# A change to a kernel

A Trainium2 kernel in Tile for eight cores. Each change is traced through the code before it is run; then its result is given, and at the end why.

## The inputs

From the reference program:

~~~python
kernel_name = 'mk_decoder_postln_d1_seqx_r8_a50914'
~~~

The reference program's inputs, by name, type and shape, before any split over the cores:

~~~text
x: bfloat16 [32, 128, 128]
ctx_1024: bfloat16 [32, 128, 128]
L0_attn_W_q: bfloat16 [128, 128]
L0_attn_W_k: bfloat16 [128, 128]
L0_attn_W_v: bfloat16 [128, 128]
L0_attn_W_o: bfloat16 [128, 128]
L0_attn_W_down_kv: bfloat16 [128, 32]
L0_attn_W_up_k: bfloat16 [32, 128]
L0_attn_W_up_v: bfloat16 [32, 128]
L0_xattn_Wv: bfloat16 [128, 128]
L0_xattn_bv: bfloat16 [128]
L0_xattn_Wo: bfloat16 [128, 128]
L0_xattn_bo: bfloat16 [128]
L0_ffn_ln_g: bfloat16 [128]
L0_ffn_ln_b: bfloat16 [128]
L0_ffn_router_w: bfloat16 [128, 8]
L0_ffn_eg: bfloat16 [8, 128]
L0_ffn_eb: bfloat16 [8, 128]
L0_ffn_W1: bfloat16 [8, 128, 512]
L0_ffn_b1: bfloat16 [8, 512]
L0_ffn_W2: bfloat16 [8, 128, 512]
L0_ffn_b2: bfloat16 [8, 512]
L0_ffn_Wo: bfloat16 [8, 512, 128]
L0_ffn_bo: bfloat16 [8, 128]
~~~

## The kernel

This version passes the check below. Parts that the changes do not touch are left out, as marked.

~~~python
import contextlib
import numpy as np
from concourse import mybir, bass, dve_ops
F32 = mybir.dt.float32
BF = mybir.dt.bfloat16
FH = mybir.dt.float16
I32 = mybir.dt.int32
U32 = mybir.dt.uint32
ALU = mybir.AluOpType
AF = mybir.ActivationFunctionType
AX = mybir.AxisListType
ET = mybir.EngineType
NOVT = 4
NOVB = 2 * NOVT
W0, W1_, W2_, W3_, W4, W5, W6, W7, W8, W9, W10 = (0, 0, 0, 0, 0, 0, 0, 0, 0, 0, 0)
def input_shard_spec():
    m = ("core_a", "core_b", "hbm")
    return {"x": (m, None, None), "ctx_1024": (m, None, None)}
def _pack(parts):
    off, cols, o = {}, [], 0
    for n, a in parts:
        a = np.asarray(a)
        full = np.zeros((128, a.shape[1]), a.dtype)
        full[: a.shape[0]] = a
        off[n] = (o, o + a.shape[1])
        cols.append(full)
        o += a.shape[1]
    return off, np.ascontiguousarray(np.concatenate(cols, axis=1))
# ... lines 29 to 77 left out
def kernel(tc, ins, outs):
    nc = tc.nc
    A = lambda n: ins["L0_attn_" + n]
    X = lambda n: ins["L0_xattn_" + n]
# ... lines 82 to 84 left out
    V = nc.vector
    PO = nc.gpsimd
    tt, ts, stt = V.tensor_tensor, V.tensor_scalar, V.scalar_tensor_tensor
    act = nc.scalar.activation
    SC = float(1.0 / np.sqrt(128.0))
    def mmx(out, lhsT, rhs, start, stop, **k):
        mm(out, lhsT=lhsT, rhs=rhs, start=start, stop=stop, skip_group_check=True, **k)
    def bc(ap, shape):
        return ap.to_broadcast(shape)
    def row(ap):
        return ap.rearrange("p (o t) -> p o t", o=1)
    with tc.sbuf_pool(name="sb", bufs=1) as P1, tc.sbuf_pool(name="sb2", bufs=3) as P2, contextlib.ExitStack() as ctx_stack:
        def sb(shape, dt, name):
            return P1.tile(shape, dt, name=name)
        def rot(shape, dt, name):
            return P2.tile(shape, dt, name=name)
# ... lines 101 to 110 left out
        def K(n, r0=0, r1=128):
            t, a, b = ctab[n]
            return t[r0:r1, a:b]
# ... lines 114 to 124 left out
        PO.affine_select(out=identh[:], in_=onesm[:], pattern=[[-1, 128]], compare_op=ALU.is_equal, fill=0.0, base=0, channel_multiplier=1)
        S, C, G_ = nc.sync.dma_start, nc.scalar.dma_start, PO.dma_start
# ... lines 127 to 170 left out
        PO_ = ctx_stack.enter_context(tc.psum_pool(name="po", bufs=1))
        PM = ctx_stack.enter_context(tc.psum_pool(name="pm", bufs=1))
        ps_stack = ctx_stack.enter_context(contextlib.ExitStack())
        PP = ps_stack.enter_context(tc.psum_pool(name="ps", bufs=1))
        def psum(shape, dt=F32):
            return PM.tile(shape, dt, name="m", bufs=3)
        late = []
        def sbank(k):
            return late[0].tile([128, 512], F32, name="x", bufs=4) if late else PP.tile([128, 512], F32, name=f"s{k}", bufs=2)
        with tc.manual_schedule():
            def warm(n, dst, start=False, w=None):
                w = w or dst.shape[-1]
                for _ in range(n):
                    mmx(dst[:, 0:w], wt[:, 0:128], wt[:, 0:w], start, False)
# ... lines 185 to 187 left out
            ST = sb([128, 256], BF, "ST")
# ... lines 189 to 196 left out
            MT = sb([64, 128], FH, "MT")
            V.tensor_copy(out=MT[:], in_=mt_ps[:])
            tt(out=MT[32:64, :], in0=mt_ps[32:64, :], in1=MT[32:64, :], op=ALU.subtract)
            xT = sb([128, 512], BF, "xT")
            act(out=xT[:], in_=xT_ps[:], func=AF.Copy)
            ak_ps = psum([128, 128])
# ... lines 203 to 214 left out
            for bh in range(2):
                sl = slice(256 * bh, 256 * bh + 256)
                act(out=kT[:, sl], in_=k_ps[bh][:, 0:256], func=AF.Copy)
                for j in range(4):
                    (V if bh == 0 else PO).tensor_scalar(out=km[:, j, sl], in0=kT[:, sl], scalar1=K("mask")[:, j:j + 1], scalar2=None, op0=ALU.mult)
                if bh == 0:
                    act(out=qx[:, :, :, 0, :], in_=qv, func=AF.Copy)
# ... lines 222 to 226 left out
            wx_ps = PO_.tile([128, 4, 128], F32, name="o", bufs=1)
# ... lines 228 to 232 left out
            vv = v_ps[:].rearrange("p b (h d) -> p b h d", h=16)
            act(out=vx[:, :, :, 0, 0:8], in_=vv, func=AF.Copy, scale=K("mAB")[:, 0:1])
            act(out=WoX[:], in_=wx_ps[:], func=AF.Copy)
            x1 = sb([128, 4, 128], F32, "x1"); x1h = sb([128, 4, 128], FH, "x1h")
            bl = sb([128, 4, 8, 2, 1], F32, "bl")
            mv1 = sb([128, 4, 2], F32, "mv1"); lv1 = sb([128, 4], F32, "lv1"); rs1 = sb([128, 4], F32, "rs1"); nm1 = sb([128, 4], F32, "nm1")
            def score_ops(n, k):
                bp, g = units[n]
                s2 = sbank(k)
                ops = []
                for j in range(4):
                    for b in range(2):
                        for h in range(2):
                            bb = 2 * bp + b
                            ops.append((s2[64 * h:64 * h + 64, :].rearrange("p (b j t) -> p b j t", b=2, j=4)[:, b, j, :],
                                        km[32 * g:32 * g + 32, j, bb * 128 + 64 * h:bb * 128 + 64 * h + 64],
                                        qx[32 * g:32 * g + 32, bb, h, k, :], j == 0 and b == 0, j == 3 and b == 1, (32 * g, 64 * h)))
                return s2, ops
            def scores(a, b):
                sa, oa = score_ops(a, 1) if a is not None and a < 8 else (None, [])
                sb_, ob_ = score_ops(b, 0) if b < 8 else (None, [])
                seq = []
                for i in range(8):
# ... lines 256 to 262 left out
                if oa:
                    pr = P2.tile([128, 2, 2, 4, 64], FH, name="pr", bufs=4)
                    act(out=pr[:, 1].rearrange("p b j t -> p (b j t)"), in_=sa[:], func=AF.Exp, scale=K("scol"))
                    act(out=pr[:, 0].rearrange("p b j t -> p (b j t)"), in_=sds[a][:], func=AF.Exp, scale=SC)
                    prs[a] = pr
            sds, prs = {}, {}
            units = [(bp, g) for bp in range(2) for g in range(4)]
            def pv(bp, g, pr, o_ps):
                for b in range(2):
                    for jj in range(2):
                        pair = 2 * g + jj
                        for k in range(2):
                            for hp in range(2):
                                oo = o_ps[64 * hp:64 * hp + 64, b, pair]
                                mmx(oo if k == 0 else oo[:, ::-1, :], pr[:, k, b, 2 * jj + hp, :],
                                    vx[:, 2 * bp + b, 2 * pair + hp].rearrange("p a c -> p (a c)"),
                                    g == 0 and b == 0 and jj == 0 and k == 0, g == 3 and b == 1 and jj == 1 and k == 1, tile_position=(0, 64 * hp))
            z1t, oTt, ont = {}, {}, {}
            def fin_a(bp, o_ps):
                bs = slice(2 * bp, 2 * bp + 2)
                o_v = o_ps[:, 0:288].rearrange("p (b a h d) -> p b a h d", b=2, a=8, h=2)
                V.reciprocal(out=bl[:, bs], in_=o_v[:, :, :, :, 8:9])
                on = rot([128, 32, 8], FH, "on")
                tt(out=on[:], in0=o_v.rearrange("p b a h d -> p (b a h) d")[:, :, 0:8], in1=bc(bl[:, bs].rearrange("p b a h o -> p (b a h) o"), [128, 32, 8]), op=ALU.mult)
                ont[bp] = on
            def fin_z(bp, za, zb):
                z1t[bp] = [za[:, 0:128], zb[:, 0:128] if zb is not None else za[:, 128:256]]
                for b in range(2):
                    mmx(z1t[bp][b], xT[:, (2 * bp + b) * 128:(2 * bp + b + 1) * 128], ident, b == 0 or zb is not None, False)
            def fin_b(bp):
                on = ont[bp]
                oT_ps = psum([128, 2, 128], FH)
                for b in range(2):
                    nc.tensor.transpose(oT_ps[:, b, :], on[:, 16 * b:16 * b + 16].rearrange("p a b -> p (a b)"), ident)
                oT = rot([128, 2, 128], FH, "oT")
                if bp == 0:
                    V.tensor_copy(out=oT[:], in_=oT_ps[:])
                else:
                    act(out=oT[:], in_=oT_ps[:], func=AF.Copy)
                oTt[bp] = oT
            def fin_c(bp):
                z1, oT = z1t[bp], oTt[bp]
                bs = slice(2 * bp, 2 * bp + 2)
                for b in range(2):
                    for hp in range(2):
                        for half in range(2):
                            mmx(z1[b][64 * half:64 * half + 64, :], oT[:, b, 64 * hp:64 * hp + 64], WoX[:, 2 * half + hp, :], False, hp == 1, tile_position=(0, 64 * half))
            def fin_s(bp):
                z1 = z1t[bp]
                bs = slice(2 * bp, 2 * bp + 2)
                s6 = [rot([128, 6], F32, f"bnst{b}") for b in range(2)]
                for b in range(2):
                    V.bn_stats(out=s6[b][:], in_=z1[b])
                for b in range(2):
                    V.bn_aggr(out=mv1[:, 2 * bp + b, :], in_=s6[b][:])
                act(out=lv1[:, bs], in_=mv1[:, bs, 1], func=AF.Ln, bias=epst[:, 0:1])
                act(out=rs1[:, bs], in_=lv1[:, bs], func=AF.Exp, scale=-0.5)
            def fin_d(bp):
                z1 = z1t[bp]
                bs = slice(2 * bp, 2 * bp + 2)
                b0 = 2 * bp
                stt(out=nm1[:, bs], in0=mv1[:, bs, 0], scalar=-1.0, in1=rs1[:, bs], op0=ALU.mult, op1=ALU.mult)
                def on_v(dst, b):
                    ts(out=dst[:, b0 + b, :], in0=z1[b], scalar1=mv1[:, b0 + b, 0:1], scalar2=rs1[:, b0 + b:b0 + b + 1], op0=ALU.subtract, op1=ALU.mult)
                def on_a(dst, b):
                    act(out=dst[:, b0 + b, :], in_=z1[b], func=AF.Identity, scale=rs1[:, b0 + b:b0 + b + 1], bias=nm1[:, b0 + b:b0 + b + 1])
                on = on_v if bp else on_a
                on(x1h, 0)
                on(x1h, 1)
                fx[bp] = on_a
            fx = {}
            def fin_x(bp):
                fx[bp](x1, 0)
                fx[bp](x1, 1)
# ... lines 337 to 339 left out
            def xat_a(bp):
                b0 = 2 * bp
                g_ps = psum([128, 2, 32])
                for b in range(2):
                    for g in range(4):
                        mmx(g_ps[32 * g:32 * g + 32, b, :], x1h[:, b0 + b, 32 * g:32 * g + 32], ct[:, b0 + b, 32 * g:32 * g + 32], b == 0, b == 1, tile_position=(0, 32 * g))
                gps[bp] = g_ps
            gps = {}
            def xat_g(bp):
                b0 = 2 * bp
                g_ps = gps[bp]
                bs = slice(b0, b0 + 2)
                stt(out=gm[:, bs, :], in0=g_ps[:], scalar=SC, in1=bc(row(K("neg")), [128, 2, 32]), op0=ALU.mult, op1=ALU.add)
                V.tensor_reduce(out=nmx[:, bs], in_=gm[:, bs, :], axis=AX.X, op=ALU.max, negate=True)
            def xat_e(bp):
                b0 = 2 * bp
                for b in range(b0, b0 + 2):
                    act(out=pe[:, b, :], in_=gm[:, b, :], func=AF.Exp, bias=nmx[:, b:b + 1], accum_out=sm[:, b:b + 1])
            def xat_b(bp):
                b0 = 2 * bp
                bs = slice(b0, b0 + 2)
                V.reciprocal(out=rsm[:, bs, 0], in_=sm[:, bs])
                tt(out=bd[:, bs, :], in0=pe[:, bs, :], in1=bc(rsm[:, bs], [128, 2, 32]), op=ALU.mult)
                o1_ps = psum([128, 256])
                for b in range(2):
                    for g in range(4):
                        mmx(o1_ps[32 * g:32 * g + 32, b * 128:(b + 1) * 128], bd[32 * g:32 * g + 32, b0 + b, :],
                            vpT[32 * g:32 * g + 32, (b0 + b) * 128:(b0 + b + 1) * 128], b == 0, b == 1, tile_position=(32 * g, 32 * g))
                o1t[bp] = o1_ps
            o1t = {}
            def xat_c(bp):
                V.tensor_copy(out=o1[:, 256 * bp:256 * bp + 256], in_=o1t[bp][:])
            colf = sb([128, 3], F32, "colf"); rwf = sb([128, 8], F32, "rwf"); GCr = sb([128, 136], F32, "GCr"); rl = sb([128, 8], FH, "rl")
            PO.tensor_copy(out=colf[:], in_=cols[:])
            PO.tensor_copy(out=rwf[:], in_=rw[:])
            PO.tensor_scalar(out=GCr[:, 128:136], in0=rwf[:], scalar1=colf[:, 1:2], scalar2=None, op0=ALU.mult)
            PO.tensor_scalar(out=GCr[:, 0:128], in0=K("cent"), scalar1=colf[:, 1:2], scalar2=None, op0=ALU.mult)
            wT = sb([128, 2, 128], BF, "wT"); cT = sb([128, 512], BF, "cT"); vpT = sb([128, 512], FH, "vpT")
            GC = sb([128, 264], FH, "GC"); brow = sb([128, 8], F32, "brow"); egT = sb([128, 6, 8], F32, "egT"); B2x = sb([128, 8, 4, 128], BF, "B2x")
            rh = GC[:, 128:136]
            gcp = []
            def prep(n):
# ... lines 382 to 390 left out
                if n == 2:
                    vp_ps = psum([128, 512])
                    mmx(vp_ps[:], wT[:, 0, :], cT[:], True, True)
                    ts(out=vpT[:], in0=vp_ps[:], scalar1=colf[:, 0:1], scalar2=None, op0=ALU.add)
                if n == 3:
                    gc_ps = psum([128, 272])
# ... lines 397 to 412 left out
                if n in (4, 5):
                    for e in range(4 * (n - 4), 4 * (n - 4) + 4):
                        PO.tensor_copy(out=B2x[:, e], in_=bc(egT[:, 2:6, e:e + 1], [128, 4, 128]))
            scores(None, 0)
            scores(0, 1)
            ts(out=vx[:, :, :, 1, 0:8], in0=vv, scalar1=K("mAB")[:, 1:2], scalar2=None, op0=ALU.mult)
            scores(1, 2)
            z2s = sb([128, 4, 128], F32, "z2s")
            mv2 = sb([128, 4, 2], F32, "mv2"); lv2 = sb([128, 2, 4], F32, "lv2"); rs3 = sb([128, 4], F32, "rs3"); rs2 = sb([128, 4], F32, "rs2")
            sd3 = sb([128, 4], F32, "sd3"); eq3 = sb([128, 4], F32, "eq3")
            nTh = sb([128, 512], FH, "nTh"); nTl = sb([128, 512], FH, "nTl"); dg = sb([128, 4, 128], FH, "dg")
            vs = sb([128, 4], F32, "vs"); junk = sb([128, 4, 128], FH, "junk"); vt = sb([128, 4], F32, "vt")
            x2 = sb([128, 4, 128], F32, "x2")
            m8 = sb([128, 4, 8], F32, "m8"); i8 = sb([128, 4, 8], U32, "i8"); lg = sb([128, 4, 8], F32, "lg")
            z2, xct, nTt, lgt = {}, {}, {}, {}
            def z_in(bp):
                z2[bp] = sbank(bp) if bp else sbank(0)
                mmx(z2[bp][:, 0:256], K("row0"), bc(row(bor[:]), [128, 2, 128]), True, False)
            def z_a(bp):
                for b in range(2):
                    mmx(z2[bp][:, b * 128:b * 128 + 128], o1[:, (2 * bp + b) * 128:(2 * bp + b + 1) * 128], wT[:, 1, :], False, b == 1)
            def z_e(bp):
                tt(out=z2s[:, 2 * bp:2 * bp + 2, :], in0=z2[bp][:, 0:256].rearrange("p (b d) -> p b d", b=2), in1=x1[:, 2 * bp:2 * bp + 2, :], op=ALU.add)
            def z_t(bp):
                nT_ps = psum([128, 256])
                for b in range(2):
                    nc.tensor.transpose(nT_ps[:, b * 128:(b + 1) * 128], z2s[:, 2 * bp + b, :], K("identf"))
                nTt[bp] = nT_ps
            def z_s(bp):
                s6 = [rot([128, 6], F32, f"bnst{b}") for b in range(2)]
                for b in range(2):
                    V.bn_stats(out=s6[b][:], in_=z2s[:, 2 * bp + b, :])
                for b in range(2):
                    V.bn_aggr(out=mv2[:, 2 * bp + b, :], in_=s6[b][:])
            def z_b(bp):
                sl = slice(256 * bp, 256 * bp + 256)
                bs = slice(2 * bp, 2 * bp + 2)
                act(out=nTh[:, sl], in_=nTt[bp][:], func=AF.Copy)
                tt(out=nTl[:, sl], in0=nTt[bp][:], in1=nTh[:, sl], op=ALU.subtract)
                act(out=lv2[:, 0, bs], in_=mv2[:, bs, 1], func=AF.Ln, bias=epst[:, 1:2], scale=1.0 + 1e-5)
                act(out=sd3[:, bs], in_=lv2[:, 0, bs], func=AF.Exp, scale=0.5)
                act(out=rs3[:, bs], in_=lv2[:, 0, bs], func=AF.Exp, scale=-0.5)
                for b in range(2 * bp, 2 * bp + 2):
                    act(out=dg[:, b, :], in_=ident, func=AF.Copy, scale=sd3[:, b:b + 1])
            def z_x2(bp):
                bs = slice(2 * bp, 2 * bp + 2)
                act(out=lv2[:, 1, bs], in_=mv2[:, bs, 1], func=AF.Ln, bias=epst[:, 0:1])
                act(out=rs2[:, bs], in_=lv2[:, 1, bs], func=AF.Exp, scale=-0.5)
                PO.tensor_scalar(out=eq3[:, bs], in0=mv2[:, bs, 1], scalar1=1e-5, scalar2=1e-10, op0=ALU.mult, op1=ALU.add)
                for b in range(2 * bp, 2 * bp + 2):
                    PO.tensor_scalar(out=x2[:, b, :], in0=z2s[:, b, :], scalar1=mv2[:, b, 0:1], scalar2=rs2[:, b:b + 1], op0=ALU.subtract, op1=ALU.mult)
            def z_b2(bp):
                lg_ps = psum([128, 2, 8])
                lgt[bp] = lg_ps
                xct[bp] = sbank(bp)
                xc_ps = xct[bp][:, 0:256].rearrange("p (b d) -> p b d", b=2)
                for b in range(2):
                    nh = nTh[:, (2 * bp + b) * 128:(2 * bp + b + 1) * 128]
                    mmx(lg_ps[:, b, :], nh, rh, b == 0, False)
                    mmx(lg_ps[:, b, :], nh, rl[:], False, False)
                    mmx(xc_ps[:, b, :], nh, GC[:, 0:128], b == 0, False)
                for b in range(2):
                    mmx(lg_ps[:, b, :], nTl[:, (2 * bp + b) * 128:(2 * bp + b + 1) * 128], rh, False, b == 1)
            def z_b3(bp):
                xc_ps = xct[bp][:, 0:256].rearrange("p (b d) -> p b d", b=2)
                for b in range(2):
                    mmx(xc_ps[:, b, :], dg[:, 2 * bp + b, :], GC[:, 136:264], False, b == 1)
            def z_c(bp):
                xc_ps = xct[bp][:, 0:256].rearrange("p (b d) -> p b d", b=2)
                for b in range(2 * bp, 2 * bp + 2):
                    act(out=junk[:, b, :], in_=xc_ps[:, b % 2, :], func=AF.Square, accum_out=vs[:, b:b + 1])
            def z_r(bp):
                for b in range(2):
                    bb = 2 * bp + b
                    stt(out=lg[:, bb, :], in0=lgt[bp][:, b, :], scalar=rs3[:, bb:bb + 1], in1=brow[:], op0=ALU.mult, op1=ALU.add)
                for b in range(2 * bp, 2 * bp + 2):
                    V.max(out=m8[:, b, :], in_=lg[:, b, :])
                for b in range(2 * bp, 2 * bp + 2):
                    V.max_index(out=i8[:, b, :], in_max=m8[:, b, :], in_values=lg[:, b, :])
            def acc_init(bp, js=range(4)):
                for j in js:
                    for b in (2 * bp, 2 * bp + 1):
                        mmx(acc[32 * b:32 * b + 32, j, :], K("identf")[:, j::4], x2[:, b, :], j == 0, False, tile_position=(0, 32 * b))
            for n in range(8):
# ... lines 497 to 499 left out
                if g == 0:
                    o_ps = sbank(0) if bp else PO_.tile([128, 512], F32, name="o", bufs=1)
# ... lines 502 to 513 left out
                if n == 4:
                    scores(7, 8)
                    fin_z(0, PO_.tile([128, 512], F32, name="o", bufs=1), None)
# ... lines 517 to 549 left out
            z_b(0)
            z_x2(0)
            z_b2(0)
            z_t(1)
            z_s(1)
            z_b3(0)
            z_r(0)
            z_b(1)
            z_c(0)
            z_b2(1)
            z_b3(1)
            acc = PO_.tile([128, 4, 128], F32, name="o", bufs=1)
            acc_init(0, (0, 1))
            z_r(1)
            z_c(1)
            dl = sb([128, 4], F32, "dl"); ex = sb([128, 4], F32, "ex")
            idf = sb([128, 4, 2], F32, "idf")
            oh = sb([128, 4, 2, 8], FH, "oh")
            def top2():
                V.tensor_copy(out=idf[:], in_=i8[:, :, 0:2])
                tt(out=dl[:], in0=m8[:, :, 1], in1=m8[:, :, 0], op=ALU.subtract)
                tt(out=oh[:].rearrange("p a b c -> p (a b) c"), in0=bc(row(K("iota8")), [128, 8, 8]),
                   in1=bc(idf[:].rearrange("p a (b o) -> p (a b) o", o=1), [128, 8, 8]), op=ALU.is_equal)
            def top2b():
                act(out=ex[:], in_=dl[:], func=AF.Exp)
            top2()
            top2b()
            z_x2(1)
            M = sb([128, 4, 8], FH, "M")
            tt(out=M[:], in0=oh[:, :, 0, :], in1=oh[:, :, 1, :], op=ALU.add)
            R_b = psum([128, 512])
            R_ps = R_b[:, 0:40].rearrange("p (a b) -> p a b", b=8)
            mmx(R_ps[:, 0:4, :].rearrange("p j e -> p (j e)"), K("tri"), M[:].rearrange("p j e -> p (j e)"), True, False)
            for j in range(3):
                mmx(R_ps[:, j + 1:4, :], K("ones"), bc(M[:, j:j + 1, :], [128, 3 - j, 8]), False, False)
            V.tensor_copy(out=Mp[:, :, 0:8], in_=M[:])
            for j in range(4):
                mmx(R_ps[:, 4, 0:1], Mp[:, j], K("ones")[:, 0:1], False, j == 3)
            acc_init(0, (2, 3))
            warm(7, sbank(0), True, 128)
            e1 = sb([128, 4], F32, "e1"); g12 = sb([128, 4, 2], F32, "g12"); r4 = sb([128, 4], F32, "r4")
            lv4 = sb([128, 4], F32, "lv4"); dum = sb([128, 4], F32, "dum")
            xh = sb([128, 4, 128], BF, "xh")
            g12h = sb([128, 4, 2], FH, "g12h")
            ge = sb([128, 4, 2, 8], FH, "ge"); gate = sb([128, 4, 8], FH, "gate")
            def gates_lead():
                stt(out=vt[:], in0=vs[:], scalar=1.0 / 128, in1=eq3[:], op0=ALU.mult, op1=ALU.add)
                act(out=lv4[:], in_=vt[:], func=AF.Ln)
                act(out=r4[:], in_=lv4[:], func=AF.Exp, scale=-0.5)
                act(out=dum[:, 0:1], in_=r4[:, 3:4], func=AF.Silu)
            def scale_x():
                for bp in range(2):
                    tt(out=xh[:, 2 * bp:2 * bp + 2, :], in0=xct[bp][:, 0:256].rearrange("p (b d) -> p b d", b=2), in1=bc(r4[:, 2 * bp:2 * bp + 2].rearrange("p (b o) -> p b o", o=1), [128, 2, 128]), op=ALU.mult)
            def gates_mid():
                ts(out=e1[:], in0=ex[:], scalar1=1.0, scalar2=None, op0=ALU.add)
                V.reciprocal(out=g12[:, :, 0], in_=e1[:])
                tt(out=g12[:, :, 1], in0=g12[:, :, 0], in1=ex[:], op=ALU.mult)
            def gates_tail():
                tt(out=ge[:].rearrange("p a b c -> p (a b) c"), in0=oh[:].rearrange("p a b c -> p (a b) c"),
                   in1=bc(g12[:].rearrange("p a (b o) -> p (a b) o", o=1), [128, 8, 8]), op=ALU.mult)
                V.tensor_copy(out=g12h[:], in_=g12[:])
                tt(out=gate[:], in0=ge[:, :, 0, :], in1=ge[:, :, 1, :], op=ALU.add)
            gates_lead()
            R = sb([128, 4, 8], F32, "R")
            sv = sb([128, 4, 8], F32, "sv")
            stt(out=sv[:], in0=R_ps[:, 0:4, :], scalar=1.0, in1=M[:], op0=ALU.add, op1=ALU.mult)
            cnt = sb([128, 1], F32, "cnt")
            V.tensor_copy(out=cnt[:], in_=R_ps[:, 4, 0:1])
            V.tensor_copy(out=R[:], in_=R_ps[:, 0:4, :])
            Pst = sb([128, 8, 4, 128], FH, "Pst")
            def build_p(e, eng):
                for j in range(4):
                    eng.tensor_scalar(out=Pst[:, e, j, :], in0=K("iota"), scalar1=sv[:, j, e:e + 1], scalar2=None, op0=ALU.is_equal)
            nb6 = sb([128, 6], F32, "nb6"); nov = sb([128, 1], FH, "nov"); novf = sb([128, 1], F32, "novf")
            ob = sb([128, 1], F32, "ob"); oe = sb([128, 1], F32, "oe"); obh = sb([128, 1], FH, "obh")
            B1 = sb([128, NOVB], F32, "B1"); B = sb([128, NOVB], FH, "B")
            gd1 = sb([128, 64], F32, "gd1"); gd2 = sb([128, 64], F32, "gd2"); gdm = sb([128, 1], F32, "gdm"); gdo = sb([128, 1], F32, "gdo")
            bad = sb([128, 1], FH, "bad"); badi = sb([1, 1], I32, "badi")
            eid = sb([1, NOVB], I32, "eid"); obb = sb([128, 8], F32, "obb")
            ts(out=nb6[:], in0=K("thr"), scalar1=cnt[:], scalar2=None, op0=ALU.is_lt)
            build_p(0, V)
            V.tensor_reduce(out=novf[:], in_=nb6[:], axis=AX.X, op=ALU.add)
            scale_x()
            build_p(1, V)
            V.tensor_copy(out=nov[:], in_=novf[:])
            gates_mid()
            ps_stack.close()
            PQ = ctx_stack.enter_context(tc.psum_pool(name="pq", bufs=1))
            def psx(shape, dt=F32):
                return PQ.tile(shape, dt, name="x", bufs=4)
            gates_tail()
            def ob_mm():
                ob_ps = psum([128, 40])
                mmx(ob_ps[:, 0:1], K("tri8"), nov[:], True, True)
                V.tensor_copy(out=ob[:], in_=ob_ps[:, 0:1])
                V.tensor_copy(out=obh[:], in_=ob_ps[:, 0:1])
                tt(out=oe[:], in0=ob[:], in1=novf[:], op=ALU.add)
            build_p(2, PO)
            def overflow_a():
                ts(out=B1[:], in0=K("kio"), scalar1=oe[:], scalar2=None, op0=ALU.is_lt)
                stt(out=B[:], in0=K("kio"), scalar=ob[:], in1=B1[:], op0=ALU.is_ge, op1=ALU.mult)
                eb_ps = psum([128, 64])
                mmx(eb_ps[:, 16:24], bc(obh[0:8], [8, 128]), identh[0:8, 0:8], True, False)
                mmx(eb_ps[0:1, 0:NOVB], K("pid8"), B[:], False, True)
                ebt.append(eb_ps)
            ebt = []
            def overflow_b():
                V.tensor_copy(out=eid[:], in_=ebt[0][0:1, 0:NOVB])
                ts(out=obb[:], in0=ebt[0][:, 16:24], scalar1=64.0, scalar2=-127.0, op0=ALU.mult, op1=ALU.add)
                _, evs = nc.values_load_multi_w_load_instructions(eid[0:1, 0:NOVB], engines=[ET.SP], min_val=0, max_val=7)
                for k in range(NOVB):
                    ev = evs[k]
                    S(out=stW[k][0][:, 0, :], in_=Fi("W1")[bass.ds(ev, 1)].rearrange("o d h -> d (o h)"))
                    S(out=stW[k][0][:, 1, :], in_=Fi("W2")[bass.ds(ev, 1)].rearrange("o d h -> d (o h)"))
                    S(out=stW[k][1][:], in_=Fi("Wo")[bass.ds(ev, 1)].rearrange("o (c p) d -> p (o c) d", p=128))
            def flag_a():
                rr = bl[:].rearrange("p a b c d -> p (a b c d)")
                PO.tensor_scalar(out=gd1[:], in0=rr, scalar1=1.2e-7, scalar2=None, op0=ALU.is_ge)
                PO.tensor_scalar(out=gd2[:], in0=rr, scalar1=4.0, scalar2=None, op0=ALU.is_le)
                PO.tensor_tensor(out=gd2[:], in0=gd2[:], in1=gd1[:], op=ALU.mult)
                PO.tensor_scalar(out=gdo[:], in0=oe[:], scalar1=float(NOVB) + 0.5, scalar2=None, op0=ALU.is_lt)
            def flag_b():
                V.tensor_reduce(out=gdm[:], in_=gd2[:], axis=AX.X, op=ALU.min)
                ts(out=bad[:], in0=gdm[:], scalar1=gdo[:], scalar2=0.5, op0=ALU.mult, op1=ALU.is_lt)
            def flag_c():
                bad_ps = psum([128, 64])
                mmx(bad_ps[0:1, 0:1], bad[:], K("ones")[:, 0:1], True, True)
                V.tensor_copy(out=badi[:], in_=bad_ps[0:1, 0:1])
            t1 = sb([128, 4, 8], F32, "t1"); t2 = sb([128, 4, 8], F32, "t2")
            t3 = sb([128, 4, 2, 8], F32, "t3"); os_ = sb([128, 4, 2], F32, "os")
            Bx = sb([128, NOVB, 64], FH, "Bx")
            egO = sb([128, 6, NOVB], F32, "egO")
            B2o = sb([128, NOVT, 4, 128], BF, "B2o")
            def overflow_slots():
                tt(out=t1[:], in0=R[:], in1=bc(row(obb[:]), [128, 4, 8]), op=ALU.add)
                stt(out=t2[:], in0=R[:], scalar=127.5, in1=t1[:], op0=ALU.is_gt, op1=ALU.mult)
                for c in range(2):
                    tt(out=t3[:, :, c, :], in0=oh[:, :, c, :], in1=t2[:], op=ALU.mult)
                V.tensor_reduce(out=os_[:].rearrange("p a b -> p (a b)"), in_=t3[:].rearrange("p a b c -> p (a b) c"), axis=AX.X, op=ALU.add)
                PO.tensor_copy(out=Bx[:], in_=bc(B[:].rearrange("p (k o) -> p k o", o=1), [128, NOVB, 64]))
            def overflow_params():
                eo_ps = psum([128, 6, NOVB])
                for w in range(2):
                    mmx(eo_ps[:, w, :], eg8[:, w, :], B[0:8, :], w == 0, False)
                for c in range(4):
                    mmx(eo_ps[:, 2 + c, :], b28[:, c * 128:(c + 1) * 128], B[0:8, :], False, c == 3)
                V.tensor_copy(out=egO[:], in_=eo_ps[:])
                for i in range(NOVT):
                    for hf in range(2):
                        PO.tensor_copy(out=B2o[:, i, :, 64 * hf:64 * hf + 64], in_=bc(egO[:, 2:6, 2 * i + hf:2 * i + hf + 1], [128, 4, 64]))
            def overflow_p(j):
                for c in range(2):
                    ts(out=Pov[c][:, j, :], in0=K("iov"), scalar1=os_[:, j, c:c + 1], scalar2=None, op0=ALU.is_equal)
                PO.tensor_tensor(out=Pov[2][:, j, :], in0=Pov[0][:, j, :], in1=Pov[1][:, j, :], op=ALU.add)
            NS = 64 * NOVB
            Pov = [sb([128, 4, NS], FH, f"Pov{c}") for c in range(3)]
            NT = 8 + NOVT
            st = [dict() for _ in range(NT)]
            def Pj(t, j):
                return Pst[:, t, j, :] if t < 8 else Pov[2][:, j, (t - 8) * 128:(t - 7) * 128]
            def gather(t):
                i = t - 8
                xg = psum([128, 132])
                for j in range(4):
                    mmx(xg[:, 0:128], xh[:, j, :], Pj(t, j), j == 0, False)
                st[t]["xg"] = xg
            def gather_e(t):
                i = t - 8
                xg = st[t]["xg"]
                xe = rot([128, 128], BF, "xe")
                if t < 8:
                    act(out=xe[:], in_=xg[:, 0:128], func=AF.Identity, scale=egT[:, 0, t:t + 1], bias=egT[:, 1, t:t + 1])
                else:
                    for hf in range(2):
                        k = 2 * i + hf
                        act(out=xe[:, 64 * hf:64 * hf + 64], in_=xg[:, 64 * hf:64 * hf + 64], func=AF.Identity, scale=egO[:, 0, k:k + 1], bias=egO[:, 1, k:k + 1])
                st[t]["xe"] = xe
            def gather_g(t):
                i = t - 8
                xg = st[t]["xg"]
                for j in range(4):
                    if t < 8:
                        mmx(xg[:, 128:129], Pj(t, j), gate[:, j, t:t + 1], False, j == 3)
                    else:
                        for c in range(2):
                            mmx(xg[:, 128:129], Pov[c][:, j, i * 128:(i + 1) * 128], g12h[:, j, c:c + 1], False, j == 3 and c == 1)
            def gather_s(t):
                xg = st[t]["xg"]
                gs = rot([128, 1], F32, "gs")
                act(out=gs[:], in_=xg[:, 128:129], func=AF.Copy)
                st[t]["gs"] = gs
            def scat(t):
                pt = psum([128, 4, 128], FH)
                for j in range(4):
                    nc.tensor.transpose(pt[:, j, :], Pj(t, j), ident)
                st[t]["pt"] = pt
            def g_op(t):
                G = P2.tile([128, 4, 128], FH, name="G", bufs=4)
                act(out=G[:], in_=st[t]["pt"][:], func=AF.Copy, scale=st[t]["gs"][:])
                st[t]["G"] = G
            def w_mm(t, w):
                i = t - 8
                xe = st[t]["xe"]
                if w == 1:
                    st[t]["sel"] = bc(K("id8")[:, t:t + 1], [128, 128]) if t < 8 else Bx[:, 2 * i:2 * i + 2].rearrange("p a b -> p (a b)")
                xx, sel = psx([128, 512]), st[t]["sel"]
                st[t][f"x{w}"] = xx
                for c in range(4):
# ... lines 758 to 760 left out
                    if t < 8:
                        mmx(xx[:, cs], (W1, W2)[w][:, t, cs], xe[:], w == 1 and c == 0, c == 3)
                    else:
                        for hf in range(2):
                            mmx(xx[:, c * 128 + 64 * hf:c * 128 + 64 * hf + 64], stW[2 * i + hf][0][:, w, cs], xe[:, 64 * hf:64 * hf + 64], w == 1 and c == 0 and hf == 0, c == 3 and hf == 1)
            def parts(t):
                return (slice(0, 256), slice(256, 512)) if t == NT - 1 else (slice(0, 512),)
            def u_op(t):
                u = rot([128, 512], FH, "u")
                b2 = (B2x[:, t] if t < 8 else B2o[:, t - 8]).rearrange("p a b -> p (a b)")
                for q in parts(t):
                    V.custom_op(dve_ops.TENSOR_ADD_SAT, out=u[:, q], in0=st[t]["x1"][:, q], in1=b2[:, q], s0=20.0, s1=-20.0)
                st[t]["u"] = u
            def s_op(t):
                sl_ = rot([128, 512], FH, "s")
                for q in parts(t):
                    act(out=sl_[:, q], in_=st[t]["u"][:, q], func=AF.Silu)
                st[t]["s"] = sl_
            def h_op(t):
                h = rot([128, 4, 128], FH, "h")
                for q in parts(t):
                    V.custom_op(dve_ops.TENSOR_MUL_SAT, out=h[:].rearrange("p a b -> p (a b)")[:, q], in0=st[t]["x0"][:, q], in1=st[t]["s"][:, q], s0=1e4, s1=-1e4)
                st[t]["h"] = h
            def wo_mm(t):
# ... lines 785 to 788 left out
                for c in range(4):
                    if t < 8:
                        mmx(y[:], h[:, c, :], W3[:, t, c, :], False, c == 3)
                    else:
                        for hf in range(2):
                            mmx(y[64 * hf:64 * hf + 64, :], h[:, c, 64 * hf:64 * hf + 64], stW[2 * i + hf][1][:, c, :], False, c == 3, tile_position=(0, 64 * hf))
# ... lines 795 to 797 left out
            def comb(t):
                for j in range(4):
                    mmx(acc[:, j, :], st[t]["G"][:].rearrange("p b (i j) -> p j b i", j=4)[:, j], st[t]["ys"][:], False, t == NT - 1 and j == 3)
            for t in range(NT + 3):
# ... lines 802 to 816 left out
                    warm(2, dm, True, 128)
                elif a:
                    gather_g(t)
                    gather_e(t)
                    gather_s(t)
                if b:
                    s_op(t - 1)
                    w_mm(t - 1, 0)
                if t == 1:
                    g_op(0)
                if a and t:
                    scat(t)
                    g_op(t)
                if t == 1:
                    overflow_a()
                if t == 2:
                    acc_init(1)
                if d and t != NT + 1:
                    comb(t - 3)
                if t in (1, 2, 4):
                    build_p({1: 3, 2: 5, 4: 7}[t], V)
                if t in (0, 2):
                    build_p(t + 4, PO)
                if t == 3:
                    overflow_slots()
                if t == 3:
                    overflow_params()
                for j in {4: (0, 1), 5: (2,), 6: (3,)}.get(t, ()):
                    overflow_p(j)
                if t == 7:
                    flag_a()
                if t == 8:
                    flag_b()
                if t == 9:
                    flag_c()
                if b:
                    h_op(t - 1)
                if t == 1:
                    overflow_b()
                if c:
                    wo_mm(t - 2)
                if t == NT + 1:
                    comb(t - 3)
            flag = nc.values_load(badi[0:1, 0:1], min_val=0, max_val=128)
            late.append(PQ)
            with tc.If(flag > 0, preferred_fallthrough_block=False):
                with tc.sbuf_pool(name="slow", bufs=1) as P4:
                    def sl4(shape, dt, name):
                        return P4.tile(shape, dt, name=name)
                    col = sl4([128, 1], F32, "col"); dd = sl4([128, 128], F32, "dd"); dn = sl4([128, 128], F32, "dn")
                    tt(out=dd[:], in0=identh[:], in1=K("iota"), op=ALU.mult)
                    V.tensor_reduce(out=col[:], in_=dd[:], axis=AX.X, op=ALU.add)
                    ts(out=dd[:], in0=K("iota"), scalar1=col[:], scalar2=None, op0=ALU.subtract)
                    ts(out=dn[:], in0=dd[:], scalar1=-1.0, scalar2=None, op0=ALU.mult)
                    tt(out=dd[:], in0=dd[:], in1=dn[:], op=ALU.max)
                    act(out=dd[:], in_=dd[:], func=AF.Exp, scale=-0.01)
                    va = sl4([128, 4, 16, 9], FH, "va")
                    for b in range(4):
                        tt(out=va[:, b], in0=vx[:, b, :, 0, :], in1=vx[:, b, :, 1, :], op=ALU.add)
                    for b in range(4):
                        onb = sl4([128, 16, 8], FH, "onb")
                        for g in range(4):
# ... lines 879 to 884 left out
                            mx4 = sl4([128, 4], F32, "mx4"); l4 = sl4([128, 4], F32, "l4"); r4_ = sl4([128, 4, 1], F32, "r4_")
                            stt(out=sd4[:], in0=s_ps[:].rearrange("p (j t) -> p j t", j=4), scalar=SC, in1=bc(row(dd[:]), [128, 4, 128]), op0=ALU.mult, op1=ALU.mult)
                            V.tensor_reduce(out=mx4[:], in_=sd4[:], axis=AX.X, op=ALU.max, negate=True)
                            for j in range(4):
                                act(out=pr4[:, j, :], in_=sd4[:, j, :], func=AF.Exp, bias=mx4[:, j:j + 1], accum_out=l4[:, j:j + 1])
                            V.reciprocal(out=r4_[:, :, 0], in_=l4[:])
                            tt(out=ph4[:], in0=pr4[:], in1=bc(r4_[:], [128, 4, 128]), op=ALU.mult)
# ... lines 892 to 909 left out
                        V.bn_aggr(out=mv1[:, b, :], in_=s6[:])
                        act(out=lv1[:, b:b + 1], in_=mv1[:, b, 1:2], func=AF.Ln, bias=epst[:, 0:1])
                        act(out=rs1[:, b:b + 1], in_=lv1[:, b:b + 1], func=AF.Exp, scale=-0.5)
                        ts(out=x1[:, b, :], in0=z4[:], scalar1=mv1[:, b, 0:1], scalar2=rs1[:, b:b + 1], op0=ALU.subtract, op1=ALU.mult)
                        V.tensor_copy(out=x1h[:, b, :], in_=x1[:, b, :])
                    for bp in range(2):
# ... lines 916 to 925 left out
                        z_b(bp)
                        z_x2(bp)
                        z_b2(bp)
                        z_b3(bp)
# ... lines 930 to 932 left out
                    top2b()
                    gates_lead()
                    gates_mid()
                    scale_x()
                    gates_tail()
                    for e in range(8):
                        sel = bc(K("id8")[:, e:e + 1], [128, 128])
                        for b in range(4):
                            xg = psum([128, 128])
                            mmx(xg[:], xh[:, b, :], ident, True, True)
                            xe4 = sl4([128, 128], BF, "xe4")
                            act(out=xe4[:], in_=xg[:], func=AF.Identity, scale=egT[:, 0, e:e + 1], bias=egT[:, 1, e:e + 1])
                            xx = [sbank(0), sbank(1)]
                            for c in range(4):
# ... lines 947 to 951 left out
                            V.custom_op(dve_ops.TENSOR_ADD_SAT, out=u4[:], in0=xx[1][:], in1=B2x[:, e].rearrange("p a b -> p (a b)"), s0=20.0, s1=-20.0)
                            act(out=s4[:], in_=u4[:], func=AF.Silu)
                            V.custom_op(dve_ops.TENSOR_MUL_SAT, out=h4[:], in0=xx[0][:], in1=s4[:], s0=1e4, s1=-1e4)
                            y4 = psum([128, 128])
# ... lines 956 to 959 left out
                            ts(out=ys4[:], in0=y4[:], scalar1=1e4, scalar2=-1e4, op0=ALU.min, op1=ALU.max)
                            V.tensor_copy(out=gt4[:], in_=gate[:, b, e:e + 1])
                            stt(out=x2[:, b, :], in0=ys4[:], scalar=gt4[:], in1=x2[:, b, :], op0=ALU.mult, op1=ALU.add)
                    acc_init(0)
                    acc_init(1)
                    act(out=dum[:, 0:1], in_=s4[:, 0:1], func=AF.Sqrt, bias=epst[:, 0:1], scale=0.0)
            act(out=dum[:, 1:2], in_=st[NT - 1]["s"][:, 0:1], func=AF.Sqrt, bias=epst[:, 0:1], scale=0.0)
            sd5 = sb([128, 4], F32, "sd5")
            mv5 = sb([128, 4, 2], F32, "mv5"); rs5 = sb([128, 4], F32, "rs5")
            s6 = [rot([128, 6], F32, f"bnst{b}") for b in range(4)]
            mine = [sb([128, 2, 128], BF, f"mine{i}") for i in range(2)]
            def ln_b(i):
                for b in (2 * i, 2 * i + 1):
                    V.bn_stats(out=s6[b][:], in_=acc[:, b, :])
            def ln_s(i):
                for b in (2 * i, 2 * i + 1):
                    V.bn_aggr(out=mv5[:, b, :], in_=s6[b][:])
                act(out=sd5[:, 2 * i:2 * i + 2], in_=mv5[:, 2 * i:2 * i + 2, 1], func=AF.Sqrt, bias=epst[:, 0:1])
            def ln_r(i):
                V.reciprocal(out=rs5[:, 2 * i:2 * i + 2], in_=sd5[:, 2 * i:2 * i + 2])
            def ln_n(i):
                for b in (2 * i, 2 * i + 1):
                    ts(out=mine[i][:, b % 2, :], in0=acc[:, b, :], scalar1=mv5[:, b, 0:1], scalar2=rs5[:, b:b + 1], op0=ALU.subtract, op1=ALU.mult)
# ... lines 983 to 989 left out
            ln_n(1)
        every = [sb([128, 8, 2, 128], BF, f"every{i}") for i in range(2)]
        with tc.collective(replica_groups=[list(range(8))], shared_outs=[every[0][:], every[1][:]], sems=2) as cc:
            n = [cc.remote_dma_broadcast_einops(every[i][:], mine[i][:], remote_sem=cc.sems[i], repeat="R p a b -> S p R a b") for i in range(2)]
# ... lines 994 to 998 left out
~~~

## The check

Each version is built for the chip and then run in the instruction-level simulator with its race detector on. The run must end, and the outputs must be finite and agree with the reference within bounds. A version can fail by a data race, a semaphore race, a deadlock, NaN or inf, wrong values, a read of memory that it has not written, or a refusal by the build. The simulator fills memory that was never written with NaN and refuses most reads of bytes that still belong to an earlier tile. Tile gives a tile its slot at its first write; tiles of one tag take their slots in the order in which the code first writes them, while other ready work may be reordered; a deadlock over slots is found when the kernel is built.

## Change 1, to the kernel above

~~~diff
--- before.py
+++ after.py
@@ -574,9 +574,20 @@
                 act(out=ex[:], in_=dl[:], func=AF.Exp)
             top2()
             top2b()
-            z_x2(1)
             M = sb([128, 4, 8], FH, "M")
             tt(out=M[:], in0=oh[:, :, 0, :], in1=oh[:, :, 1, :], op=ALU.add)
+            e1 = sb([128, 4], F32, "e1"); g12 = sb([128, 4, 2], F32, "g12"); r4 = sb([128, 4], F32, "r4")
+            lv4 = sb([128, 4], F32, "lv4"); dum = sb([128, 4], F32, "dum")
+            xh = sb([128, 4, 128], BF, "xh")
+            g12h = sb([128, 4, 2], FH, "g12h")
+            ge = sb([128, 4, 2, 8], FH, "ge"); gate = sb([128, 4, 8], FH, "gate")
+            def gates_lead():
+                stt(out=vt[:], in0=vs[:], scalar=1.0 / 128, in1=eq3[:], op0=ALU.mult, op1=ALU.add)
+                act(out=lv4[:], in_=vt[:], func=AF.Ln)
+                act(out=r4[:], in_=lv4[:], func=AF.Exp, scale=-0.5)
+            gates_lead()
+            z_x2(1)
+            act(out=dum[:, 0:1], in_=rs2[:, 3:4], func=AF.Silu)
             R_b = psum([128, 512])
             R_ps = R_b[:, 0:40].rearrange("p (a b) -> p a b", b=8)
             mmx(R_ps[:, 0:4, :].rearrange("p j e -> p (j e)"), K("tri"), M[:].rearrange("p j e -> p (j e)"), True, False)
@@ -587,18 +598,8 @@
                 mmx(R_ps[:, 4, 0:1], Mp[:, j], K("ones")[:, 0:1], False, j == 3)
             acc_init(0, (2, 3))
             warm(7, sbank(0), True, 128)
-            e1 = sb([128, 4], F32, "e1"); g12 = sb([128, 4, 2], F32, "g12"); r4 = sb([128, 4], F32, "r4")
-            lv4 = sb([128, 4], F32, "lv4"); dum = sb([128, 4], F32, "dum")
-            xh = sb([128, 4, 128], BF, "xh")
-            g12h = sb([128, 4, 2], FH, "g12h")
-            ge = sb([128, 4, 2, 8], FH, "ge"); gate = sb([128, 4, 8], FH, "gate")
-            def gates_lead():
-                stt(out=vt[:], in0=vs[:], scalar=1.0 / 128, in1=eq3[:], op0=ALU.mult, op1=ALU.add)
-                act(out=lv4[:], in_=vt[:], func=AF.Ln)
-                act(out=r4[:], in_=lv4[:], func=AF.Exp, scale=-0.5)
-                act(out=dum[:, 0:1], in_=r4[:, 3:4], func=AF.Silu)
-            def scale_x():
-                for bp in range(2):
+            def scale_x(bps=(0, 1)):
+                for bp in bps:
                     tt(out=xh[:, 2 * bp:2 * bp + 2, :], in0=xct[bp][:, 0:256].rearrange("p (b d) -> p b d", b=2), in1=bc(r4[:, 2 * bp:2 * bp + 2].rearrange("p (b o) -> p b o", o=1), [128, 2, 128]), op=ALU.mult)
             def gates_mid():
                 ts(out=e1[:], in0=ex[:], scalar1=1.0, scalar2=None, op0=ALU.add)
@@ -609,16 +610,11 @@
                    in1=bc(g12[:].rearrange("p a (b o) -> p (a b) o", o=1), [128, 8, 8]), op=ALU.mult)
                 V.tensor_copy(out=g12h[:], in_=g12[:])
                 tt(out=gate[:], in0=ge[:, :, 0, :], in1=ge[:, :, 1, :], op=ALU.add)
-            gates_lead()
             R = sb([128, 4, 8], F32, "R")
             sv = sb([128, 4, 8], F32, "sv")
-            stt(out=sv[:], in0=R_ps[:, 0:4, :], scalar=1.0, in1=M[:], op0=ALU.add, op1=ALU.mult)
-            cnt = sb([128, 1], F32, "cnt")
-            V.tensor_copy(out=cnt[:], in_=R_ps[:, 4, 0:1])
-            V.tensor_copy(out=R[:], in_=R_ps[:, 0:4, :])
             Pst = sb([128, 8, 4, 128], FH, "Pst")
-            def build_p(e, eng):
-                for j in range(4):
+            def build_p(e, eng, js=range(4)):
+                for j in js:
                     eng.tensor_scalar(out=Pst[:, e, j, :], in0=K("iota"), scalar1=sv[:, j, e:e + 1], scalar2=None, op0=ALU.is_equal)
             nb6 = sb([128, 6], F32, "nb6"); nov = sb([128, 1], FH, "nov"); novf = sb([128, 1], F32, "novf")
             ob = sb([128, 1], F32, "ob"); oe = sb([128, 1], F32, "oe"); obh = sb([128, 1], FH, "obh")
@@ -626,10 +622,16 @@
             gd1 = sb([128, 64], F32, "gd1"); gd2 = sb([128, 64], F32, "gd2"); gdm = sb([128, 1], F32, "gdm"); gdo = sb([128, 1], F32, "gdo")
             bad = sb([128, 1], FH, "bad"); badi = sb([1, 1], I32, "badi")
             eid = sb([1, NOVB], I32, "eid"); obb = sb([128, 8], F32, "obb")
+            scale_x((0,))
+            stt(out=sv[:], in0=R_ps[:, 0:4, :], scalar=1.0, in1=M[:], op0=ALU.add, op1=ALU.mult)
+            build_p(0, V, (0, 1))
+            scale_x((1,))
+            build_p(0, V, (2, 3))
+            cnt = sb([128, 1], F32, "cnt")
+            V.tensor_copy(out=cnt[:], in_=R_ps[:, 4, 0:1])
+            V.tensor_copy(out=R[:], in_=R_ps[:, 0:4, :])
             ts(out=nb6[:], in0=K("thr"), scalar1=cnt[:], scalar2=None, op0=ALU.is_lt)
-            build_p(0, V)
             V.tensor_reduce(out=novf[:], in_=nb6[:], axis=AX.X, op=ALU.add)
-            scale_x()
             build_p(1, V)
             V.tensor_copy(out=nov[:], in_=novf[:])
             gates_mid()
~~~

### Trace

1. Hunks in diff order.
- Hunk 1 removes `z_x2(1)` after `top2b()`. It moves the tiles `e1, g12, r4, lv4, dum, xh, g12h, ge, gate` and `gates_lead` up, behind `M`. It drops the Silu line from `gates_lead`, calls `gates_lead()`, then `z_x2(1)`, then `act(out=dum[:, 0:1], in_=rs2[:, 3:4], func=AF.Silu)`.
- Hunk 2 removes the old definitions after `warm(7, ...)` and gives `scale_x` a parameter `bps=(0, 1)`.
- Hunk 3 removes the later `gates_lead()` call and the early `sv`, `cnt`, `R` reads of `R_ps`, and gives `build_p` a parameter `js=range(4)`.
- Hunk 4 re-adds these as `scale_x((0,))`, `sv`, `build_p(0, V, (0, 1))`, `scale_x((1,))`, `build_p(0, V, (2, 3))`, `cnt`, `R`, ahead of `nb6` and `novf`. No pool tag, bank count, shape or DMA changes.

2. Moved tiles of hunk 1. Their names, shapes and pool `P1` with `bufs=1` are the same as before, so the SBUF total does not move. `gates_mid`, `gates_tail` and the slow block use the same names, and each is defined before its first use. This closes.

3. Moved reads of `gates_lead`. Its first line is `stt(out=vt[:], in0=vs[:], scalar=1.0 / 128, in1=eq3[:], op0=ALU.mult, op1=ALU.add)`. It reads all four columns of `vs` and all four of `eq3`. Who writes each before the new call?
- `vs`: `z_c(0)` writes `accum_out=vs[:, b:b + 1]` for b = 0, 1, and `z_c(1)` for b = 2, 3. Both are called above `top2()`. All four columns are written.
- `eq3`: the printed writer is in `z_x2`: `PO.tensor_scalar(out=eq3[:, bs], in0=mv2[:, bs, 1], scalar1=1e-5, scalar2=1e-10, ...)` with `bs = slice(2 * bp, 2 * bp + 2)`. For bp = 0 the columns are 0:2, and for bp = 1 they are 2:4.

4. Is `eq3[:, 2:4]` written by the time of the new call? The printed order is `z_b(0)`, `z_x2(0)`, `z_b2(0)`, `z_t(1)`, `z_s(1)`, `z_b3(0)`, `z_r(0)`, `z_b(1)`, `z_c(0)`, `z_b2(1)`, `z_b3(1)`, `acc_init(0, (0, 1))`, `z_r(1)`, `z_c(1)`, `top2()`, `top2b()`, `M`, then `gates_lead()`, then `z_x2(1)`. Only `z_x2(0)` precedes the read. Checking the other functions: `z_b` writes `nTh, nTl, lv2, sd3, rs3, dg`; `z_r` writes `lg, m8, i8`; `z_c` writes `junk, vs`. None touches `eq3`. Before the change, `z_x2(1)` stood directly after `top2b()` and ahead of `gates_lead()`, so that call supplied the columns.

5. Could an unseen line supply them? `eq3` is created by `eq3 = sb([128, 4], F32, "eq3")` after `scores(1, 2)`, so only lines run after that can write it. Lines 497-549 are partly left out there. The value needs `mv2[:, 2:4, 1]`, which `z_s(1)` produces, and its printed call comes after that gap. A clearing write in the gap would have no purpose in the passing code, where both halves are written before the read. The printed lines show no writer, and no unseen one is assumed.

6. Could the automatic dependencies move `z_x2(1)` ahead of the read? Dependencies are tracked in the order the code issues accesses. The `stt` on Vector comes first and the Pool write `eq3[:, 2:4]` second, so the pair is a write-after-read: the write waits for the read. That is the opposite of the order the data needs. It also means the pair is ordered, so it is not a data race. The region is plainly read before it is written, on every schedule.

7. What the read yields. Columns 2 and 3 of `eq3` on 128 partitions, 8 bytes each, sit in a slot of a `bufs=1` pool whose tile has its own name. Nothing printed has written these bytes, and the simulator holds NaN there. Then `vt[:, 2:4] = vs / 128 + NaN`, `lv4[:, 2:4]` is Ln of NaN and `r4[:, 2:4]` is Exp of NaN. The Trainium skill's ScalarE activation page gives NaN in to NaN out for exp, so the function tables do not clean it up.

8. Further consumers. `scale_x((1,))` multiplies `xct[1]` by `r4[:, 2:4]`, so `xh[:, 2:4, :]` is NaN. `gather` multiplies `xh[:, j, :]` for j = 2, 3 by the selection `Pj(t, j)`; a zero selector times NaN is still NaN, so every expert tile would be spoiled. No later call of `gates_lead` on the fast path recomputes `r4`; the only other one is inside `tc.If(flag > 0, ...)`.

9. The new Silu line: `rs2[:, 3:4]` is written by `act(out=rs2[:, bs], ...)` in `z_x2(1)` just above it, on the same engine and with a tracked dependency. `dum` is a scratch output. In the slow block `gates_lead` no longer writes `dum`; there `dum[:, 0:1]` is only written again. This closes.

10. Hunk 4. `sv` reads `R_ps[:, 0:4, :]` after the last matmul into that bank. `build_p(0, V, (0, 1))` reads `sv[:, 0:2, 0:1]` after `sv` is written, and js (0, 1) plus (2, 3) cover the old range. `cnt` is written before `nb6` reads it, `nb6` before `novf`, and `R` long before `overflow_slots`.

11. PSUM tags. Does moving the reads of `R_b` and `xct` upset a slot? `R_b` takes tag `m`, and its last reader `R` precedes the `psum` in `ob_mm`. `xct[1]` is read by `scale_x((1,))` before `ps_stack.close()`. No allocation order of tag `m` or `s{k}` changes. The slow block calls `scale_x()` with the default `(0, 1)`. No deadlock follows from these lines.

12. Weighing. The one fault is `gates_lead()` reading `eq3[:, 2:4]` ahead of its sole printed writer `z_x2(1)`, and it holds on every schedule. It is met first as a read of never-written memory; the NaN in `vt`, `r4` and `xh` is its consequence. If the check names it by that symptom, the label would be NaN instead. The forecast is a failure by a read of unwritten bytes.

Verdict before the run: it reads memory that it has not written, or goes out of bounds (chance of passing: 3 in 100).

### Result

The version read memory that it had not written, or went out of bounds.

~~~text
concourse.bass_interp.WorkerFailure: Worker process crashed during simulation: 1 (exit code 1), 2 (exit code 1), 3 (exit code 1), 4 (exit code 1), 5 (exit code 1), 6 (exit code 1), 7 (exit code 1), 8 (exit code 1)
Worker 1 raised RuntimeError: Attempt to read data for sbuf tensor eq3_394 (id: 96) accessed memory that's partially uninitialized
(The other workers' errors are in this exception's `raised`, and on stderr.)
~~~

## Trying a fix

Steps 3 to 7 of the trace found this fault. The message's sbuf tensor `eq3_394` is the tile `eq3`, and "partially uninitialized" is its columns 2:4. The Pool write needs only `mv2`, so `z_b`, which already reads that column, can carry it.

~~~diff
--- before.py
+++ after.py
@@ -451,4 +451,5 @@
                 tt(out=nTl[:, sl], in0=nTt[bp][:], in1=nTh[:, sl], op=ALU.subtract)
                 act(out=lv2[:, 0, bs], in_=mv2[:, bs, 1], func=AF.Ln, bias=epst[:, 1:2], scale=1.0 + 1e-5)
+                PO.tensor_scalar(out=eq3[:, bs], in0=mv2[:, bs, 1], scalar1=1e-5, scalar2=1e-10, op0=ALU.mult, op1=ALU.add)
                 act(out=sd3[:, bs], in_=lv2[:, 0, bs], func=AF.Exp, scale=0.5)
                 act(out=rs3[:, bs], in_=lv2[:, 0, bs], func=AF.Exp, scale=-0.5)
@@ -459,5 +460,4 @@
                 act(out=lv2[:, 1, bs], in_=mv2[:, bs, 1], func=AF.Ln, bias=epst[:, 0:1])
                 act(out=rs2[:, bs], in_=lv2[:, 1, bs], func=AF.Exp, scale=-0.5)
-                PO.tensor_scalar(out=eq3[:, bs], in0=mv2[:, bs, 1], scalar1=1e-5, scalar2=1e-10, op0=ALU.mult, op1=ALU.add)
                 for b in range(2 * bp, 2 * bp + 2):
                     PO.tensor_scalar(out=x2[:, b, :], in0=z2s[:, b, :], scalar1=mv2[:, b, 0:1], scalar2=rs2[:, b:b + 1], op0=ALU.subtract, op1=ALU.mult)
~~~

`z_b(0)` and `z_b(1)` both precede `gates_lead()`, so all four columns of `eq3` are written from finished `mv2` columns. The slow block also calls `z_b(bp)` before `gates_lead()`. No tile, tag or space total changes, and the Pool instruction count stays the same. The rest is the change's reordering of `scale_x`, `build_p` and the `R_ps` reads, which traced clean; a fault hidden there is the remaining risk. Chance of passing: 92 in 100.

The patched version passed the check.

The run confirms the cure: `eq3` is written in both halves before `gates_lead()` reads it, and no second fault showed. The patched version was not run on a chip, and whether the run entered the slow block is not shown. That `z_s(0)` precedes `z_b(0)` rests on left-out lines. Nothing of the change is given up. The end of `z_s`, after its `V.bn_aggr` lines, is another place for the write; this was not run, and that `z_s` is called for the first half, and in the slow block, rests on left-out lines.

## Why change 1 failed

Tile takes its dependencies from code order, so a write issued after a read waits for that read and cannot feed it. This order comes from the code; that unwritten bytes may as a rule not be read comes from the message. Before the change, `z_x2(1)` stood ahead of `gates_lead()` and protected the read.

On a chip (not run) the two columns would hold whatever the memory held, so `r4[:, 2:4]`, and through it `xh[:, 2:4, :]`, would be computed from stray data: the result is harmed, not only the check.

The trace in hindsight. The forecast was right. Steps 3, 4 and 6 decided it, and they hold. The patched version passed, which bears out steps 9 and 10 as far as the check reaches.

In step 11, that `R` precedes the `psum` in `ob_mm` rests on left-out lines, since the call of `ob_mm` is not printed; nothing in the failure turns on it.

Step 5 rested on left-out lines; the message settles that none of them writes all of columns 2:4. The NaN chain of steps 7 and 8 was never reached, since the read itself was refused.

To carry over. When a call that reads a whole tile is moved ahead of a per-half helper, list every column range it reads and find the call that writes each one before the new position, including small side outputs such as `eq3` inside that helper.
